# A change to a kernel

A Trainium2 kernel in raw Bass for eight cores. Each change is traced through the code before it is run; then its result is given, and at the end why.

## The inputs

The reference program's inputs, by name, type and shape, before any split over the cores:

~~~text
L0_attn_x: float32 [4, 8192, 1024]
L0_attn_w_in: float32 [128, 1024]
L0_attn_w_out: float32 [1024, 128]
L0_attn_w_gate: float32 [1024, 1024]
L0_attn_b_gate: float32 [1024]
L0_attn_log_decay: float32 [64]
L0_attn_frequency: float32 [64]
L0_attn_coupling: float32 [4, 16, 16]
L0_attn_w_mlp1: float32 [4096, 1024]
L0_attn_b_mlp1: float32 [4096]
L0_attn_w_mlp2: float32 [1024, 4096]
L0_attn_b_mlp2: float32 [1024]
L0_attn_ln1_g: float32 [1024]
L0_attn_ln1_b: float32 [1024]
L0_attn_ln2_g: float32 [1024]
L0_attn_ln2_b: float32 [1024]
L0_ffn_w_gate: int32 [3072, 1024]
L0_ffn_w_up: int32 [3072, 1024]
L0_ffn_w_down: int32 [1024, 3072]
L1_attn_ln_w: float32 [1024]
L1_attn_ln_b: float32 [1024]
L1_attn_tmk: float32 [1024]
L1_attn_tmv: float32 [1024]
L1_attn_tmr: float32 [1024]
L1_attn_decay_w: float32 [1024]
L1_attn_Wk: float32 [1024, 1024]
L1_attn_Wv: float32 [1024, 1024]
L1_attn_Wr: float32 [1024, 1024]
L1_attn_Wo: float32 [1024, 1024]
L1_ffn_U1: float32 [1024, 256]
L1_ffn_V1: float32 [256, 4096]
L1_ffn_b1: float32 [4096]
L1_ffn_U2: float32 [4096, 256]
L1_ffn_V2: float32 [256, 1024]
L1_ffn_b2: float32 [1024]
~~~

## The kernel

This version passes the check below. Parts that the changes do not touch are left out, as marked.

~~~python
import math
import contextlib
import numpy as np
import concourse.bass as bass
import concourse.mybir as mybir
from concourse.bass_utils import run_bass_kernel_spmd
F32 = mybir.dt.float32
BF16 = mybir.dt.bfloat16
I32 = mybir.dt.int32
AF = mybir.ActivationFunctionType
ALU = mybir.AluOpType
D = 1024
TT = 512
NTILE = 9
TW = TT * NTILE
EPS = 1e-5
C0 = (1.0 + EPS) ** -0.5
SC = 1.0 / 127.0
CH = 64
PI2_HI = float(np.float32(math.pi / 2))
# ... lines 21 to 27 stand in the diff
NCOL = 0
for _n, _w in COLS:
    COL[_n] = NCOL
    NCOL += _w
class Own:
    def __init__(self, e, sem):
        self.e, self.sem, self.n = e, sem, 0
    def mark(self, ins):
        ins.then_inc(self.sem, 1)
        self.n += 1
    def wait(self):
        if self.n:
            self.e.wait_ge(self.sem, self.n)
class Places:
    def __init__(self):
        self.n, self.by, self.count = {}, [], []
        self.m, self.pair, self.prev, self.full = {}, [], [], []
        had = {"act": 0, "dve": 0}
        last = {0: None, 1: None}
        def bank(key, by):
            self.n[key] = len(self.by)
            had[by] += 1
            self.by.append(by)
            self.count.append(had[by])
        def duo(key, pair):
            self.m[key] = len(self.pair)
            self.pair.append(pair)
# ... lines 55 to 62 stand in the diff
        bank(("beta2", 0), "dve")
        for g in range(GA, GB):
            if g:
                turn(g + 1)
            for b in range(4):
                if b == 2:
                    if g == 0:
                        turn(1)
                    if g + 1 < GB:
                        bank(("beta", g + 1), "dve")
                        bank(("beta2", g + 1), "dve")
                bank(("gate", g, b, 0), "act")
                bank(("gate", g, b, 1), "act")
                if g == 0 and b == 0:
                    for f in range(4):
                        bank(("fold", f), "act")
                duo(("down", g, b), b % 2)
        for g in range(GB, GC):
            for i in range(32):
                bank(("up", g, i), "act")
            turn(g + 1)
            for b in range(4):
                duo(("down", g, b), b % 2)
        for g in range(GC, GD):
            for i in range(24):
                bank(("gate", g, i), "act")
                bank(("up", g, i), "dve")
            turn(g + 1)
            for b in range(4):
                duo(("down", g, b), b % 2)
        for g in range(GD, GE):
            if g == GD:
                turn(g + 1)
            for i in range(8):
# ... lines 97 to 106 stand in the diff
                for r in range(2):
# ... lines 108 to 115 stand in the diff
            if g > GE:
                for b in range(4):
                    duo(("down", g - 1, b), (g + 1) % 2)
            duo(("q", g), g % 2)
        for b in range(4):
            duo(("down", GEND - 1, b), b % 2)
def put(nc, name, shape, dtype, at):
    return nc.alloc_sbuf_tensor_at(name, shape, dtype, offset=OFF + at)
class Net:
    def __init__(self):
        nc = self.nc = bass.Bass("TRN2", target_bir_lowering=False)
        self.stack = contextlib.ExitStack()
        self.P = Places()
        d = self.d = {}
        for nm, shape in (("xs", [TW, D]), ("cols", [128, NCOL]), ("eye", [128, 128]),
                          ("bgate", [1, D]), ("bmlp2", [1, D]), ("fb2", [1, D]), ("coup", [128, 256]),
                          ("w_in", [128, 8, 128]), ("w_in2", [128, 8, 128]), ("w_outT", [128, D]),
                          ("w_gate", [128, 8, D]), ("w1", [128, 32, 8, 128]), ("w2", [128, 32, D]),
                          ("wk", [128, 8, 8, 128]), ("wv", [128, 8, 8, 128]), ("wr", [128, 8, D]), ("wo", [128, 8, D]),
                          ("u1", [128, 2, 8, 128]), ("v1", [128, 32, 2, 128]), ("u2", [128, 2, 32, 128]),
                          ("v2", [128, 2, D])):
            d[nm] = nc.dram_tensor(nm, shape, F32, kind="ExternalInput").ap()
        for nm, shape in (("wg", [128, 24, 8, 128]), ("wu", [128, 24, 8, 128]), ("wd", [128, 24, D])):
            d[nm] = nc.dram_tensor(nm, shape, I32, kind="ExternalInput").ap()
        d["out"] = nc.dram_tensor("out", [TW - TT, D], F32, kind="ExternalOutput").ap()
        for nm in ("x1", "s1", "s2", "s3"):
            d[nm] = nc.dram_tensor(nm + "_t", [TW, D], F32, kind="Internal").ap()
        d["z2"] = nc.dram_tensor("z2_t", [TW, D], BF16, kind="Internal").ap()
        self.memory()
        self.semaphores()
    def memory(self):
        nc = self.nc
        K = 2048
        def slots(name, shape, first, dtype=BF16):
            return put(nc, name, shape, dtype, K * first)
        self.w_gate = slots("w_gate", [128, 8, D], 64)
        self.w_in = slots("w_in", [128, 8, 128], 56)
        self.w_in2 = slots("w_in2", [128, 8, 128], 57)
# ... lines 154 to 369 left out
class Sync:
# ... lines 371 to 390 left out
        before = GA + t if g < GC else GB + t if g < GD else GC + t if g < GE else GD + t
# ... lines 392 to 439 left out
    def run(self):
# ... lines 441 to 477 left out
            self.load_res(g, 0)
            self.load_res(g, 1)
            if g == GD - 1:
                for b in range(4):
                    self.load_z(GD + 1, b)
            self.load_res(g, 2)
            self.load_res(g, 3)
        for b in range(4):
            self.load_z(GD + 2, b)
        for b in range(4):
            self.load_res(GD + 1, b)
        for g in range(GD + 1, GE):
            if g + 2 < GE:
                for b in range(4):
                    self.load_z(g + 2, b)
            elif g + 2 == GE:
                for b in range(4):
                    self.load_x(GE, b)
            else:
                e.wait_ge(k.mr, 2 * (g - GD))
                e.dma_start(out=k.fb2[:, :], in_=d["fb2"][0:1, :].broadcast_to([128, D])).then_inc(k.s_fb2, 16)
            if g + 1 < GE:
                for b in range(4):
                    self.load_res(g + 1, b)
            else:
                for b in range(4):
                    self.load_x(GE + 1, b)
        for g in range(GE, GEND):
            if g > GE:
                for b in range(4):
                    self.load_res(g - 1, b)
            if g + 2 < GEND:
                for b in range(4):
                    self.load_x(g + 2, b)
        for b in range(4):
            self.load_res(GEND - 1, b)
        for b in range(4):
            k.stored(e, GEND - 1, b)
# ... lines 516 to 524 stand in the diff
            for cc in range(2):
                for b in range(4):
                    if c == 0 and cc == 0:
                        k.z_done(e, g, b)
                    o = TT * cc + 128 * b
                    f = 128 * (2 * c + cc)
                    ins = e.transpose(ps[:, o:o + 128], k.zb[b][:, f:f + 128], k.ident[:, :])
            ins.then_inc(k.pg, 1)
    def beta(self, g):
        k, e = self.k, self.e
        x = k.xnT(g)
        for nm, w in (("beta", k.w_in), ("beta2", k.w_in2)):
            key = (nm, g)
            k.free(e, key)
            if nm == "beta":
                k.emptied(e, ("t", g, 3))
            for c in range(8):
                ins = e.matmul(k.bank(key)[:, :], w[:, c, :], x[:, c, :], start=(c == 0), stop=(c == 7))
            ins.then_inc(k.pg, 1)
    def fold(self):
        k, e = self.k, self.e
        e.wait_ge(k.s_fold, 80)
        for f in range(4):
            key = ("fold", f)
            k.free(e, key)
            c, o = 128 * (f // 2), TT * (f % 2)
            e.matmul(k.bank(key)[:, :], k.cpl[:, c:c + 128], k.wot[:, o:o + TT], start=True,
                     stop=True).then_inc(k.pg, 1)
    def run_a(self):
        k, e = self.k, self.e
        e.wait_ge(k.tab, 1)
        self.turn(0)
        e.wait_ge(k.wA, 32)
        self.beta(0)
        for g in range(GA, GB):
            x = k.xnT(g)
            if g:
                self.turn(g + 1)
# ... lines 563 to 567 left out
            for b in range(4):
                if b == 2:
                    if g == 0:
                        self.turn(1)
# ... lines 572 to 597 left out
    def run_b(self):
        k, e = self.k, self.e
        for g in range(GB, GC):
# ... lines 601 to 610 left out
            self.turn(g + 1)
# ... lines 612 to 624 left out
    def run_c(self):
        k, e = self.k, self.e
        for g in range(GC, GD):
# ... lines 628 to 634 left out
                    k.free(e, key)
                    for c in range(8):
                        ins = e.matmul(k.bank(key)[:, :], k.cw[:, s, c, :], x[:, c, :], start=(c == 0), stop=(c == 7))
                    ins.then_inc(k.pg, 1)
            self.turn(g + 1)
            k.emptied(e, ("up", g, 23))
            for b in range(4):
                key = ("down", g, b)
                k.duo_free(e, key)
                ps = k.duo(key)
                for c in range(24):
                    if g == GC and b == 0 and c % 8 == 0:
                        e.wait_ge(k.s_wd[c // 8], 16)
                    for h in range(2):
                        ins = e.matmul(ps[:, TT * h:TT * h + TT], k.hc[:, c, 128 * b:128 * b + 128],
                                       k.wd[:, c, TT * h:TT * h + TT], start=(c == 0), stop=(c == 23))
                ins.then_inc(k.pd, 1)
    def run_d(self):
        k, e = self.k, self.e
        for g in range(GD, GE):
            mk, mv, mr, sb = k.mixes(g)
            if g == GD:
                self.turn(g + 1)
                e.wait_ge(k.s_wk, 16)
                e.wait_ge(k.s_wv, 16)
            e.wait_ge(k.mk, 2 * (g - GD + 1))
            for i in range(8):
                key = ("k", g, i)
                k.free(e, key)
                for c in range(8):
                    ins = e.matmul(k.bank(key)[:, :], k.wk[:, i, c, :], mk[:, c, :], start=(c == 0), stop=(c == 7))
                ins.then_inc(k.pg, 1)
                if i == 0:
                    e.wait_ge(k.mv, 2 * (g - GD + 1))
                key = ("v", g, i)
                k.free(e, key)
                for c in range(8):
                    ins = e.matmul(k.bank(key)[:, :], k.wv[:, i, c, :], mv[:, c, :], start=(c == 0), stop=(c == 7))
# ... lines 673 to 679 stand in the diff
            e.wait_ge(k.mr, 2 * (g - GD))
            for b in range(4):
                banks = [k.bank(("r", g, b, h)) for h in range(2)]
                for h in range(2):
                    k.free(e, ("r", g, b, h))
                for c in range(8):
                    for h in range(2):
                        ins = e.matmul(banks[h][:, :], mr[:, c, 128 * b:128 * b + 128],
                                       k.wr[:, c, TT * h:TT * h + TT], start=(c == 0), stop=(c == 7))
# ... lines 689 to 694 stand in the diff
                ps = k.duo(key)
                for c in range(8):
                    for h in range(2):
                        ins = e.matmul(ps[:, TT * h:TT * h + TT], sb[:, c, 128 * b:128 * b + 128],
                                       k.wo[:, c, TT * h:TT * h + TT], start=(c == 0), stop=(c == 7))
                ins.then_inc(k.pd, 1)
    def v2(self, g, b):
        k, e = self.k, self.e
        key = ("down", g, b)
        if b == 0:
            e.wait_ge(k.r2, k.P.m["q", g] + 1)
        k.duo_free(e, key)
        ps = k.duo(key)
        for c in range(2):
            for h in range(2):
                ins = e.matmul(ps[:, TT * h:TT * h + TT], k.qb[:, c, 128 * b:128 * b + 128],
                               k.v2[:, c, TT * h:TT * h + TT], start=(c == 0), stop=(c == 1))
        ins.then_inc(k.pd, 1)
    def u2(self, g, j):
        k, e = self.k, self.e
        ps = k.duo(("q", g))
        if j == 0:
            k.duo_free(e, ("q", g))
        k.emptied(e, ("v1", g, j))
        for r in range(2):
            ins = e.matmul(ps[:, TT * r:TT * r + TT], k.u2[:, r, j, :], k.eh[:, j % 8, :],
                           start=(j == 0), stop=(j == 31))
        ins.then_inc(k.pu, 1)
    def rank(self, g):
        k, e = self.k, self.e
        k.emptied(e, ("t", g, 3))
        for r in range(2):
            key = ("p", g, r)
            k.free(e, key)
            for c in range(8):
                ins = e.matmul(k.bank(key)[:, :], k.u1[:, r, c, :], k.xnT0[:, c, :], start=(c == 0), stop=(c == 7))
            ins.then_inc(k.pg, 1)
    def run_e(self):
        k, e = self.k, self.e
        e.wait_ge(k.s_u1, 16)
        self.rank(GE)
        for g in range(GE, GEND):
            k.emptied(e, ("p", g, 1))
            for j in range(32):
                if g == GE and j % 16 == 0:
                    e.wait_ge(k.s_v1[j // 16], 16)
                key = ("v1", g, j)
                k.free(e, key)
                for c in range(2):
                    ins = e.matmul(k.bank(key)[:, :], k.v1[:, j, c, :], k.pb[:, c, :], start=(c == 0), stop=(c == 1))
                ins.then_inc(k.pg, 1)
                if g == GE and j == E_LAG:
# ... lines 747 to 754 stand in the diff
                    self.v2(g - 1, E_V2.index(j))
            if g + 1 < GEND:
                self.rank(g + 1)
            for j in range(32 - E_LAG, 32):
                self.u2(g, j)
        for b in range(4):
            self.v2(GEND - 1, b)
    def run(self):
        self.run_a()
        self.run_b()
        self.run_c()
        self.run_d()
        self.run_e()
class Vector:
    def __init__(self, k, e):
        self.k, self.e, self.own = k, e, Own(e, k.own_dve)
    def st(self, g, b):
        k, e, own = self.k, self.e, self.own
        s = 4 * (g % 3) + b
        x = k.x_of(g, b)
        k.x_loaded(e, g, b)
        own.mark(e.bn_stats(k.p6[:, b, 0, :], x[:, 0:TT]))
        own.mark(e.bn_stats(k.p6[:, b, 1, :], x[:, TT:D]))
        own.wait()
        own.mark(e.bn_aggr(k.pmv[:, s, :], k.p6[:, b, :, :]))
        own.wait()
        if g < GB:
            e.tensor_add(k.pve[:, s, :], k.pmv[:, s, 1:2].broadcast_to([128, 2]), k.ep[:, :]).then_inc(k.vpre, 1)
        else:
            e.tensor_scalar(k.pve[:, s, 0:1], k.pmv[:, s, 1:2], EPS, None, ALU.add).then_inc(k.vpre, 1)
    def nm(self, g, b):
        k, e = self.k, self.e
        s = 4 * (g % 3) + b
        e.wait_ge(k.ppre, k.pre_no(g, b))
        e.tensor_scalar(k.pnm[:, s, :], k.prs[:, s, :], k.pmv[:, s, 0:1], -1.0, ALU.mult, ALU.mult).then_inc(k.nmp, 1)
    def zn(self, g, b):
        k, e = self.k, self.e
        if g < GB:
            self.nm(g, b)
        s = 4 * (g % 3) + b
        e.wait_ge(k.ppre, k.pre_no(g, b))
        if GC + 1 < g < GD:
            e.wait_ge(k.zS[b], 16 * (g - GC - 1))
        if g > 0 and b == 0:
            k.full(e, ("t", g - 1, 3))
        e.tensor_scalar(k.zb[b][:, :], k.x_of(g, b)[:, :], k.pmv[:, s, 0:1], k.prs[:, s, 0:1],
                        ALU.subtract, ALU.mult).then_inc(k.z, 1)
    def pre(self, g):
        self.st(g, 0)
        self.st(g, 1)
        self.zn(g, 0)
        self.st(g, 2)
        self.zn(g, 1)
        self.st(g, 3)
        self.zn(g, 2)
        self.zn(g, 3)
# ... lines 811 to 938 left out
    def run_a(self):
# ... lines 940 to 953 left out
        for g in range(GA, GB):
            n = g + 2
            if n <= GB:
                self.st(n, 0)
                self.st(n, 1)
                self.gp(g, 0)
                self.zn(n, 0)
                self.st(n, 2)
                self.zn(n, 1)
                self.gp(g, 1)
                self.st(n, 3)
                self.zn(n, 2)
                self.eig(g + 1)
                self.zn(n, 3)
# ... lines 968 to 999 left out
    def std(self, g, b):
        k, e, own = self.k, self.e, self.own
        r = k.res_of(g, b)
        e.wait_ge(k.fin, k.fin_no(g, b))
        own.mark(e.bn_stats(k.p6[:, b, 0, :], r[:, 0:TT]))
        own.mark(e.bn_stats(k.p6[:, b, 1, :], r[:, TT:D]))
        own.wait()
        own.mark(e.bn_aggr(k.dmv[:, b, :], k.p6[:, b, :, :]))
        own.wait()
        e.tensor_add(k.dve[:, b, :], k.dmv[:, b, 1:2].broadcast_to([128, 2]), k.ep[:, :]).then_inc(k.vd, 1)
    def nmz(self, g, b):
        k, e = self.k, self.e
        n = 4 * (g - GC) + b
        e.wait_ge(k.pdv, n + 1)
        if g > GC:
            e.wait_ge(k.zd, n - 3)
        e.tensor_scalar(k.dnm[:, b:b + 1], k.drs[:, n, 0:1], k.dmv[:, b, 0:1], -1.0, ALU.mult,
                        ALU.mult).then_inc(k.nmd, 1)
    def run_c(self):
        k = self.k
        for g in range(GC, GD):
            if g > GC:
                self.stp_c(g - 1, 3)
            for i in range(24):
                self.hc(g, i)
                if g > GC:
                    if i == 1:
                        self.post_c(g - 1, 3)
                    if i == 4:
                        self.std(g - 1, 3)
                    if i == 5:
                        self.nmz(g - 1, 3)
                if g + 1 < GD:
                    if i in (8, 11, 14, 17):
                        self.st(g + 1, (i - 8) // 3)
                    if i in (10, 13, 16, 19):
                        self.zn(g + 1, (i - 10) // 3)
# ... lines 1037 to 1040 left out
            for b in range(3):
                if g + 1 == GD and b < 2:
                    for h in range(2):
                        self.mix(GD, "kv"[b], h)
                self.stp_c(g, b)
                self.post_c(g, b)
                self.std(g, b)
                self.nmz(g, b)
# ... lines 1049 to 1065 left out
    def mix(self, g, which, h):
        k, e = self.k, self.e
        out = k.mixes(g)["kvr".index(which)]
        done, scaled = {"k": (k.mk, k.uk), "v": (k.mv, k.uv), "r": (k.mr, k.ur)}[which]
        t = g - GD if which != "r" else g - GD - 1
        e.wait_ge(scaled, 8 * t + 4 * h + 4)
        c = slice(4 * h, 4 * h + 4)
        e.tensor_add(out[:, c, :], out[:, c, :], k.xd[:, c, :]).then_inc(done, 1)
# ... lines 1074 to 1078 left out
        e.tensor_mul(k.kv[i % 2][:, :], k.kf[i % 2][:, :], k.bank(key)[:, :]).then_inc(k.rv, 1)
        cast = 8 * (g - GD - 1) + i - 1
        if cast > 0:
            e.wait_ge(k.ss, cast)
        if i == 0:
            own.wait()
        n = 8 * (g - GD) + i
        e.wait_ge(k.rv, k.P.count[k.P.n[key]])
        e.tensor_tensor_scan(k.ssq[i % 2][:, :], k.dec[:, i:i + 1].broadcast_to([128, TT]), k.kv[i % 2][:, :],
                             k.scol[:, i:i + 1], ALU.mult, ALU.add).then_inc(k.sc, 1)
        e.wait_ge(k.sc, n + 1)
        own.mark(e.tensor_copy(k.scol[:, i:i + 1], k.ssq[i % 2][:, TT - 1:TT]))
    def ro(self, g, b):
        k, e = self.k, self.e
        key = ("down", g, b)
        k.emptied(e, ("r", g, b, 1))
        k.duo_full(e, key)
        r = k.rbuf[b]
        e.tensor_mul(r[:, :], r[:, :], k.duo(key)[:, :]).then_inc(k.r2, 1)
    def y_d(self, g, b):
        k, e = self.k, self.e
        n = 4 * (g - GD) + b
        e.wait_ge(k.r2, k.P.m["down", g, b] + 1)
        k.res_loaded(e, g, b)
        r = k.rbuf[b]
        e.scalar_tensor_tensor(r[:, :], k.res[b][:, :], k.drs[:, n, 1:2], r[:, :], ALU.mult,
                               ALU.add).then_inc(k.ya, 1)
    def stp_d(self, g, b):
        self.e.wait_ge(self.k.ya, 4 * (g - GD - 1) + b + 1)
        self.stp(g, b, self.k.rbuf[b])
    def post_d(self, g, b):
        self.post(g, b, self.k.rbuf[b])
    def run_d(self):
        k, e, own = self.k, self.e, self.own
        g = GD
        self.stp_c(g - 1, 3)
        for i in range(8):
            self.state(g, i)
# ... lines 1117 to 1133 stand in the diff
            n = g + 2
            if g > GD + 1:
# ... lines 1136 to 1141 stand in the diff
                        self.y_d(g - 1, 3)
                    if i == 1:
                        self.stp_d(g - 1, 3)
                    if i == 2:
                        self.post_d(g - 1, 3)
                if i == 3:
                    self.mix(g, "r", 0)
                if i == 5:
                    self.mix(g, "r", 1)
            if n == GE:
                self.st(n, 0)
                self.st(n, 1)
            if g + 1 < GE:
                self.difference(g + 1)
                self.mix(g + 1, "k", 0)
            else:
                self.ev_turn(GE)
            if n == GE:
                self.zn(n, 0)
                self.zn(n, 1)
            self.ro(g, 0)
            self.y_d(g, 0)
            if g + 1 < GE:
                self.mix(g + 1, "k", 1)
            self.stp_d(g, 0)
            if g + 1 < GE:
                self.mix(g + 1, "v", 0)
            self.ro(g, 1)
            self.post_d(g, 0)
            self.y_d(g, 1)
            if g + 1 < GE:
                self.mix(g + 1, "v", 1)
            self.stp_d(g, 1)
            if n == GE:
                self.st(n, 2)
                self.zn(n, 2)
            self.ro(g, 2)
            self.post_d(g, 1)
            self.y_d(g, 2)
            self.stp_d(g, 2)
            if n == GE:
                self.st(n, 3)
                self.zn(n, 3)
    def y_e(self, g, b):
        k, e = self.k, self.e
        key = ("down", g, b)
        k.duo_full(e, key)
        e.tensor_add(k.ye[b][:, :], k.duo(key)[:, :], k.fb2[:, :]).then_inc(k.r2, 1)
        e.wait_ge(k.r2, k.P.m[key] + 1)
        self.stp(g, b, k.ye[b])
    def rank(self, g):
        k, e = self.k, self.e
        for r in range(2):
            key = ("p", g, r)
            k.full(e, key)
            e.tensor_copy(k.pb[:, r, :], k.bank(key)[:, :]).then_inc(k.rv, 1)
    def post_e(self, g, b):
        self.post(g, b, self.k.ye[b])
    def run_e(self):
        k, e, own = self.k, self.e, self.own
        for g in range(GE, GEND):
            n = g + 1
            if g == GE:
                self.ro(g - 1, 3)
                self.rank(g)
                self.y_d(g - 1, 3)
                self.post_d(g - 1, 2)
                self.stp_d(g - 1, 3)
                self.post_d(g - 1, 3)
                e.wait_ge(k.s_fb2, 16)
            more = n < GEND
            if more:
# ... lines 1214 to 1230 stand in the diff
            if more:
                self.ev_turn(n)
            if g > GE:
                self.y_e(g - 1, 3)
                self.post_e(g - 1, 3)
                k.duo_full(e, ("down", g - 1, 3))
            if more:
                self.rank(n)
            key = ("q", g)
            e.wait_ge(k.pu, 32 * (g - GE + 1))
            ps = k.duo(key)
            e.tensor_copy(k.qb[:, :, :].rearrange("p r f -> p (r f)"), ps[:, :]).then_inc(k.r2, 1)
        self.y_e(GEND - 1, 0)
        for b in range(1, 4):
            self.y_e(GEND - 1, b)
            self.post_e(GEND - 1, b - 1)
        self.post_e(GEND - 1, 3)
    def run(self):
        self.run_a()
        self.run_b()
        self.run_c()
        self.run_d()
        self.run_e()
class Scalar:
    def __init__(self, k, e):
        self.k, self.e, self.own = k, e, Own(e, k.own_act)
    def ev_turn(self, g):
        k, e = self.k, self.e
        x = k.xnT(g)
        gain, bias = (k.g1, k.ln1b) if g < GB else (k.gd, k.lnb)
        for c in range(4):
            key = ("t", g, c)
            k.full(e, key)
            if c == 0 and g > GD and g < GE:
                e.wait_ge(k.mk, 2 * (g - GD))
                e.wait_ge(k.mv, 2 * (g - GD))
                if g > GD + 1:
# ... lines 1268 to 1270 left out
            self.own.mark(e.activation(x[:, f, :], ps[:, 0:TT], AF.Identity, bias=bias[:, f:f + 1],
                                       scale=gain[:, f:f + 1]))
            e.activation(x[:, f + 1, :], ps[:, TT:2 * TT], AF.Identity, bias=bias[:, f + 1:f + 2],
                         scale=gain[:, f + 1:f + 2]).then_inc(k.ra, 1)
# ... lines 1275 to 1285 left out
    def fin_block(self, g, b):
        k, e = self.k, self.e
        s = 4 * (g % 2) + b
        if GC <= g < GD:
            e.wait_ge(k.r2, k.P.m["down", g, b] + 1)
        elif g < GC:
            e.wait_ge(k.pst, k.fin_no(g, b))
        else:
            e.wait_ge(k.pst, k.fin_no(g, b) - 36)
        r = k.res_of(g, b)
        e.activation(r[:, :], r[:, :], AF.Identity, bias=k.qnm[:, s:s + 1], scale=1.0).then_inc(k.fin, 1)
        self.store(g, b)
    def z_d(self, g, b):
        k, e = self.k, self.e
        n = 4 * (g - GC) + b
        e.wait_ge(k.nmd, n + 1)
        if b == 0:
            k.full(e, ("t", g + 1, 3))
        z = k.z_of(g, b)
        e.activation(z[:, :], k.res_of(g, b)[:, :], AF.Identity, bias=k.dnm[:, b:b + 1],
                     scale=k.drs[:, n, 0:1]).then_inc(k.zd, 1)
        e.wait_ge(k.zd, n + 1)
        rows = k.d["z2"][128 * n:128 * n + 128, :]
        e.dma_start(out=rows, in_=z[:, :]).then_inc(k.zS[b], 16)
    def fold(self):
        k, e = self.k, self.e
        for f in range(4):
# ... lines 1313 to 1316 left out
            e.activation(w[:, o:o + TT], k.bank(key)[:, :], AF.Copy, bias=0.0, scale=1.0).then_inc(k.ra, 1)
    def run_a(self):
# ... lines 1319 to 1322 left out
        e.activation(k.mag[:, 0:1], k.ld, AF.Sigmoid, bias=0.0, scale=1.0).then_inc(k.trig, 1)
        e.activation(k.dec, k.dw, AF.Sigmoid, bias=0.0, scale=1.0).then_inc(k.trig, 1)
        e.activation(k.sm[:, 0:1], k.fr, AF.Sin, bias=0.0, scale=0.5).then_inc(k.trig, 1)
        e.wait_ge(k.ang, 1)
        e.activation(k.sm[:, 1:2], k.sm[:, 2:3], AF.Sin, bias=0.0, scale=1.0).then_inc(k.trig, 1)
        e.wait_ge(k.drv, 5)
        self.ev_turn(0)
        for g in range(GA, GB):
            if g and g + 1 < GB:
                self.ev_turn(g + 1)
            for b in range(4):
# ... lines 1334 to 1337 left out
                for h in range(2):
                    key = ("gate", g, b, h)
                    k.full(e, key)
                    e.activation(k.gbuf[b % 2][:, TT * h:TT * h + TT], k.bank(key)[:, :], AF.Sigmoid, bias=0.0,
                                 scale=1.0).then_inc(k.ra, 1)
# ... lines 1343 to 1348 left out
                e.activation(x[:, :], x[:, :], AF.Identity, bias=k.pnm[:, s, 1:2],
                             scale=k.prs[:, s, 1:2]).then_inc(k.xl, 1)
    def run_b(self):
        k, e = self.k, self.e
        for g in range(GB, GC):
            for i in range(32):
# ... lines 1355 to 1359 left out
                e.activation(h, k.bank(key)[:, :], AF.Silu, bias=k.b1[:, i:i + 1], scale=1.0).then_inc(k.ra, 1)
                if i == 3 and g > GB:
                    self.fin_block(g - 1, 3)
            for b in range(3):
                self.fin_block(g, b)
    def run_c(self):
        k, e = self.k, self.e
        for g in range(GC, GD):
            for i in range(24):
# ... lines 1369 to 1372 left out
                e.activation(k.sg[i % 2][:, :], k.bank(key)[:, :], AF.Silu, bias=0.0, scale=SC).then_inc(k.ra, 1)
                if i == 3:
                    self.fin_block(g - 1, 3)
                if i == 6 and g > GC:
                    self.z_d(g - 1, 3)
            if g == GD - 1:
                self.ev_turn(GD)
                self.scale(GD, "k", 0, 8)
                self.scale(GD, "v", 0, 8)
            for b in range(3):
                self.fin_block(g, b)
                self.z_d(g, b)
    def scale(self, g, which, c0, c1):
        k, e = self.k, self.e
        out = k.mixes(g)["kvr".index(which)]
        nom, sem = {"k": (k.nomk, k.uk), "v": (k.nomv, k.uv), "r": (k.nomr, k.ur)}[which]
        if c0 == 0:
            e.wait_ge(k.dd, 2 * (g - GD + 1))
        for c in range(c0, c1):
            e.activation(out[:, c, :], k.dif[:, c, :], AF.Copy, bias=0.0, scale=nom[:, c:c + 1]).then_inc(sem, 1)
    def k_out(self, g, i):
        k, e = self.k, self.e
        key = ("k", g, i)
        k.full(e, key)
        if i >= 2:
            k.emptied(e, ("v", g, i - 2))
        elif g > GD:
            k.emptied(e, ("v", g - 1, i + 6))
        e.activation(k.kf[i % 2][:, :], k.bank(key)[:, :], AF.Copy, bias=0.0, scale=1.0).then_inc(k.ra, 1)
    def cast(self, g, i):
        k, e = self.k, self.e
        e.wait_ge(k.sc, 8 * (g - GD) + i + 1)
        e.activation(k.mixes(g)[3][:, i, :], k.ssq[i % 2][:, :], AF.Copy, bias=0.0, scale=1.0).then_inc(k.ss, 1)
    def sig(self, g, b):
        k, e = self.k, self.e
        if g > GD + 1:
            e.wait_ge(k.pst, k.fin_no(g - 1, b) - 36)
        for h in range(2):
            key = ("r", g, b, h)
            k.full(e, key)
            e.activation(k.rbuf[b][:, TT * h:TT * h + TT], k.bank(key)[:, :], AF.Sigmoid, bias=0.0,
                         scale=1.0).then_inc(k.ra, 1)
    def run_d(self):
        g = GD
        self.ev_turn(g + 1)
        for i in range(8):
# ... lines 1419 to 1446 stand in the diff
            self.sig(g, 1)
            if more:
# ... lines 1449 to 1455 stand in the diff
        for g in range(GE, GEND):
            for j in range(32):
                key = ("v1", g, j)
                k.full(e, key)
                m = 32 * (g - GE) + j
                if m >= 8:
                    e.wait_ge(k.pu, m - 7)
# ... lines 1463 to 1470 stand in the diff
                    self.fin_block(g - 1, (j - 14) // 6)
        self.fin_block(GEND - 2, 3)
        for b in range(4):
            self.fin_block(GEND - 1, b)
    def run(self):
        self.run_a()
        self.run_b()
        self.run_c()
        self.run_d()
        self.run_e()
class Pool:
    def __init__(self, k, e):
        self.k, self.e, self.own = k, e, Own(e, k.own_pool)
    def rs(self, g, b):
        k, e = self.k, self.e
        s = 4 * (g % 3) + b
        w = 2 if g < GB else 1
        e.wait_ge(k.vpre, k.pre_no(g, b))
        e.tensor_tensor(k.prs[:, s, 0:w], k.pve[:, s, 0:w], k.half[:, 0:w], ALU.pow).then_inc(k.ppre, 1)
    def rd(self, g, b):
        k, e = self.k, self.e
        n = 4 * (g - GC) + b
        e.wait_ge(k.vd, n + 1)
        e.tensor_tensor(k.drs[:, n, :], k.dve[:, b, :], k.half[:, :], ALU.pow).then_inc(k.pdv, 1)
    def rq(self, g, b):
        k, e = self.k, self.e
        s = 4 * (g % 2) + b
        e.wait_ge(k.vpost, k.fin_no(g, b))
        e.tensor_tensor(k.qrs[:, s:s + 1], k.qve[:, s:s + 1], k.half[:, 0:1], ALU.pow).then_inc(k.ppost, 1)
    def load(self, dst, src, sem):
        self.e.dma_start(out=dst, in_=src).then_inc(sem, 16)
    def add_a(self, g, b):
        k, e = self.k, self.e
        x = k.x_of(g, b)
        e.wait_ge(k.xl, 4 * g + b + 1)
        e.wait_ge(k.r2, k.P.m["down", g, b] + 1)
        e.tensor_add(x[:, :], x[:, :], k.gbuf[b % 2][:, :]).then_inc(k.pa, 1)
# ... lines 1508 to 1563 left out
    def run_b(self):
# ... lines 1565 to 1576 left out
        for g in range(GB, GC):
# ... lines 1578 to 1586 left out
            self.rq(g, 0)
            self.add_b(g, 2)
            self.rq(g, 1)
            self.add_b(g, 3)
            self.rq(g, 2)
            self.rq(g, 3)
    def run_c(self):
# ... lines 1594 to 1597 left out
        for g in range(GC, GD):
            if g > GC:
                self.rq(g - 1, 3)
# ... lines 1601 to 1608 left out
                self.load(k.wk[:, :, :, :], d["wk"][:, :, :, :], k.s_wk)
                k.full(e, ("up", g, 7))
                self.load(k.wv[:, :, :, :], d["wv"][:, :, :, :], k.s_wv)
                k.full(e, ("up", g, 11))
                self.load(k.wr[:, :, :], d["wr"][:, :, :], k.s_wr)
                k.full(e, ("up", g, 15))
                self.load(k.wo[:, :, :], d["wo"][:, :, :], k.s_wo)
            for b in range(3):
                self.rq(g, b)
                self.rd(g, b)
    def run_d(self):
        k, e, d = self.k, self.e, self.k.d
        self.rq(GD - 1, 3)
        self.rd(GD - 1, 3)
        for g in range(GD + 1, GE):
            if g > GD + 1:
                self.rq(g - 1, 3)
            if g + 2 == GE:
                self.rs(GE, 0)
                self.rs(GE, 1)
            if g + 1 == GE:
                k.full(e, ("k", g, 1))
                self.load(k.u1[:, :, :, :], d["u1"][:, :, :, :], k.s_u1)
                k.full(e, ("k", g, 5))
                self.load(k.v1[:, 0:16, :, :], d["v1"][:, 0:16, :, :], k.s_v1[0])
                k.full(e, ("k", g, 7))
                self.load(k.v1[:, 16:32, :, :], d["v1"][:, 16:32, :, :], k.s_v1[1])
                k.full(e, ("v", g, 7))
                self.load(k.u2[:, :, :, :], d["u2"][:, :, :, :], k.s_u2)
                self.load(k.v2[:, :, :], d["v2"][:, :, :], k.s_v2)
            self.rq(g, 0)
            self.rq(g, 1)
            if g + 2 == GE:
                self.rs(GE, 2)
            self.rq(g, 2)
            if g + 2 == GE:
                self.rs(GE, 3)
    def run_e(self):
        for g in range(GE, GEND):
            if g == GE:
                self.rq(g - 1, 3)
            if g + 1 < GEND:
                for b in range(4):
                    self.rs(g + 1, b)
            if g > GE:
                for b in range(4):
                    self.rq(g - 1, b)
        for b in range(4):
            self.rq(GEND - 1, b)
    def run(self):
        self.run_a()
        self.run_b()
        self.run_c()
        self.run_d()
        self.run_e()
def build_fused():
    k = Net()
    blk = k.stack.enter_context(k.nc.Block())
    @blk.tensor
    def _(e):
        Tensor(k, e).run()
    @blk.vector
    def _(e):
        Vector(k, e).run()
    @blk.scalar
    def _(e):
        Scalar(k, e).run()
    @blk.gpsimd
    def _(e):
        Pool(k, e).run()
    @blk.sync
    def _(e):
        Sync(k, e).run()
    k.stack.close()
    return k.nc
def stage_s(W):
    W = np.asarray(W)
    o, i = W.shape[0] // 128, W.shape[1] // 128
    return np.ascontiguousarray(W.reshape(o, 128, i, 128).transpose(3, 0, 2, 1))
def stage_t(W):
    W = np.asarray(W)
    i = W.shape[1] // 128
    return np.ascontiguousarray(W.reshape(W.shape[0], i, 128).transpose(2, 1, 0))
def stage_cols(v):
    return np.ascontiguousarray(np.asarray(v).reshape(-1, 128).T)
_NCS = {}
def _get_nc(name, fn):
    if name not in _NCS:
# ... lines 1697 to 1755 left out
~~~

## The check

Each version is built for the chip and then run in the instruction-level simulator with its race detector on. The run must end, and the outputs must be finite and agree with the reference within bounds. A version can fail by a data race, a semaphore race, a deadlock, NaN or inf, wrong values, a read of memory that it has not written, or a refusal by the build. The simulator fills memory that was never written with NaN and refuses most reads of bytes that still belong to an earlier tile. The race detector takes semaphore waits and drains, with what follows from them, as order. Queue order serves between TensorE's matmuls and transposes, except in the row-tile case below; on another engine it does not order a compute instruction's write after an earlier compute instruction's read, whatever the distance. It also counts as data races, when nothing orders them, two engines on one PSUM bank and 32-partition quadrant, reads included; two matmuls from different row tiles of one tiling mode into one bank and quadrant; and two Pool instructions in which different Q7 cores both read or both write the same 16 partitions, the cores being counted from each operand's start partition. A wait on an engine's compute instruction covers its earlier compute instructions. Most reads of SBUF or PSUM bytes last written under another tensor's name are refused, padding included.

## Change 1, to the kernel above

~~~diff
--- before.py
+++ after.py
@@ -21,7 +21,7 @@
 PI2_LO = math.pi / 2 - PI2_HI
 OFF = 16512
 GA, GB, GC, GD, GE, GEND = 0, 9, 18, 27, 36, 44
-E_TURN, E_LAG, E_V2 = 24, 4, (6, 12, 18, 27)
+E_TURN, E_LAG, E_V2 = (23, 26), 4, (6, 12, 18, 28)
 COLS = (("b1", 32), ("ln1g", 8), ("ln1b", 8), ("ln2g", 8), ("ln2b", 8), ("lnw", 8), ("lnb", 8), ("tmk", 8),
         ("tmv", 8), ("tmr", 8), ("dw", 8), ("fb1", 32), ("flag", 1), ("ld", 1), ("fr", 1))
 COL = {}
@@ -55,8 +55,8 @@
             self.prev.append(last[pair])
             self.full.append(sum(key[0] == "down" for key in self.m))
             last[pair] = self.m[key]
-        def turn(g):
-            for c in range(4):
+        def turn(g, part=0, of=1):
+            for c in range(4 // of * part, 4 // of * (part + 1)):
                 bank(("t", g, c), "act" if g < GB or GD <= g < GE else "dve")
         turn(0)
         bank(("beta", 0), "dve")
@@ -97,10 +97,11 @@
                 bank(("k", g, i), "act")
                 bank(("v", g, i), "dve")
             if g > GD:
-                turn(g + 1)
                 for b in range(4):
                     bank(("r", g, b, 0), "act")
                     bank(("r", g, b, 1), "act")
+                    if b == 0:
+                        turn(g + 1)
                     duo(("down", g, b), b % 2)
         for g in range(GE, GEND):
             if g == GE:
@@ -108,8 +109,8 @@
                     bank(("p", g, r), "dve")
             for j in range(32):
                 bank(("v1", g, j), "act")
-                if j == E_TURN and g + 1 < GEND:
-                    turn(g + 1)
+                if j in E_TURN and g + 1 < GEND:
+                    turn(g + 1, E_TURN.index(j), 2)
             if g + 1 < GEND:
                 for r in range(2):
                     bank(("p", g + 1, r), "dve")
@@ -516,9 +517,9 @@
 class Tensor:
     def __init__(self, k, e):
         self.k, self.e = k, e
-    def turn(self, g):
-        k, e = self.k, self.e
-        for c in range(4):
+    def turn(self, g, part=0, of=1):
+        k, e = self.k, self.e
+        for c in range(4 // of * part, 4 // of * (part + 1)):
             key = ("t", g, c)
             k.free(e, key)
             ps = k.bank(key)[:, :].bitcast(BF16)
@@ -673,7 +674,6 @@
                 ins.then_inc(k.pg, 1)
             if g == GD:
                 continue
-            self.turn(g + 1)
             if g == GD + 1:
                 e.wait_ge(k.s_wr, 16)
                 e.wait_ge(k.s_wo, 16)
@@ -689,6 +689,7 @@
                         if c == 7:
                             ins.then_inc(k.pg, 1)
                 if b == 0:
+                    self.turn(g + 1)
                     e.wait_ge(k.ss, 8 * (g - GD))
                 key = ("down", g, b)
                 k.duo_free(e, key)
@@ -747,8 +748,8 @@
                     e.wait_ge(k.s_u2, 16)
                 if j >= E_LAG:
                     self.u2(g, j - E_LAG)
-                if j == E_TURN and g + 1 < GEND:
-                    self.turn(g + 1)
+                if j in E_TURN and g + 1 < GEND:
+                    self.turn(g + 1, E_TURN.index(j), 2)
                 if g > GE and j in E_V2:
                     if g == GE + 1 and j == E_V2[0]:
                         e.wait_ge(k.s_v2, 16)
@@ -1117,17 +1118,15 @@
             if i == 0:
                 self.post_c(g - 1, 3)
             if i == 1:
-                self.std(g - 1, 3)
-            if i == 2:
-                self.nmz(g - 1, 3)
                 self.difference(g + 1)
+            if i == 3:
+                self.mix(g + 1, "k", 0)
             if i == 4:
-                self.mix(g + 1, "k", 0)
+                self.mix(g + 1, "k", 1)
             if i == 5:
-                self.mix(g + 1, "k", 1)
+                self.mix(g + 1, "v", 0)
             if i == 6:
-                self.mix(g + 1, "v", 0)
-        self.mix(g + 1, "v", 1)
+                self.mix(g + 1, "v", 1)
         own.wait()
         own.mark(e.tensor_mul(k.scol[:, :], k.scol[:, :], k.flag[:, 0:1].broadcast_to([128, 8])))
         for g in range(GD + 1, GE):
@@ -1136,6 +1135,11 @@
                 self.ro(g - 1, 3)
             for i in range(8):
                 self.state(g, i)
+                if g == GD + 1:
+                    if i == 0:
+                        self.std(GD - 1, 3)
+                    if i == 1:
+                        self.nmz(GD - 1, 3)
                 if g > GD + 1:
                     if i == 0:
                         self.post_d(g - 1, 2)
@@ -1214,17 +1218,19 @@
                 self.st(n, 0)
                 self.st(n, 1)
                 self.zn(n, 0)
-                self.st(n, 2)
-                self.zn(n, 1)
-                self.st(n, 3)
             if g > GE:
                 self.y_e(g - 1, 0)
             if more:
+                self.st(n, 2)
+                self.zn(n, 1)
+            if g > GE:
+                self.post_e(g - 1, 0)
+                self.y_e(g - 1, 1)
+            if more:
+                self.st(n, 3)
                 self.zn(n, 2)
                 self.zn(n, 3)
             if g > GE:
-                self.post_e(g - 1, 0)
-                self.y_e(g - 1, 1)
                 self.post_e(g - 1, 1)
                 self.y_e(g - 1, 2)
                 self.post_e(g - 1, 2)
@@ -1419,28 +1425,31 @@
             self.k_out(g, i)
             if i == 0:
                 self.fin_block(g - 1, 3)
-            if i in (3, 4):
-                self.scale(g + 1, "k", 4 * i - 12, 4 * i - 8)
-            if i in (5, 6):
-                self.scale(g + 1, "v", 4 * i - 20, 4 * i - 16)
-        self.z_d(g - 1, 3)
+            if i in (2, 3):
+                self.scale(g + 1, "k", 4 * i - 8, 4 * i - 4)
+            if i in (4, 5):
+                self.scale(g + 1, "v", 4 * i - 16, 4 * i - 12)
         for g in range(GD + 1, GE):
             more = g + 1 < GE
             for i in range(8):
                 self.k_out(g, i)
                 if i:
                     self.cast(g, i - 1)
-                if i < 4:
-                    self.scale(g, "r", 2 * i, 2 * i + 2)
+                if i < 5:
+                    self.scale(g, "r", (0, 1, 3, 4, 6)[i], (1, 3, 4, 6, 8)[i])
+                if g == GD + 1 and i == 4:
+                    self.z_d(GD - 1, 3)
                 if g > GD + 1:
-                    if i == 1:
+                    if i == 0:
+                        self.fin_block(g - 1, 1)
+                    if i == 2:
                         self.fin_block(g - 1, 2)
-                    if i == 4:
+                    if i == 5:
                         self.fin_block(g - 1, 3)
             self.cast(g, 7)
+            self.sig(g, 0)
             if more:
                 self.ev_turn(g + 1)
-            self.sig(g, 0)
             if more:
                 self.scale(g + 1, "k", 0, 8)
                 self.scale(g + 1, "v", 0, 4)
@@ -1449,7 +1458,6 @@
                 self.scale(g + 1, "v", 4, 8)
             self.fin_block(g, 0)
             self.sig(g, 2)
-            self.fin_block(g, 1)
             self.sig(g, 3)
     def run_e(self):
         k, e = self.k, self.e
@@ -1463,8 +1471,8 @@
                 e.activation(k.eh[:, j % 8, :], k.bank(key)[:, :], AF.Gelu_apprx_tanh, bias=k.fb1[:, j:j + 1],
                              scale=1.0).then_inc(k.ra, 1)
                 if j == 3 and g == GE:
-                    self.fin_block(g - 1, 2)
-                    self.fin_block(g - 1, 3)
+                    for b in (1, 2, 3):
+                        self.fin_block(g - 1, b)
                 if j == 3 and g > GE + 1:
                     self.fin_block(g - 2, 3)
                 if g > GE and j in (14, 20, 26):
~~~

### Trace

1. Hunks in order.
 - Constants: `E_TURN` becomes `(23, 26)`, and the last `E_V2` becomes 28.
 - `Places.turn`: takes `part, of`, bank keys `("t", g, c)`.
 - Places D: `turn(g + 1)` moves after the two `r` banks of b = 0.
 - Places E: the turn is split over j = 23 and 26.
 - `Tensor.turn` and its calls in D and E: the same moves, with `pg` increments.
 - Vector D: `std`/`nmz` of (GD-1, 3) move into GD+1 (`vd`, `nmd`); `difference` and the mixes shift (`dd`, `mk`, `mv`).
 - Vector E: `st`, `zn`, `y_e` and `post_e` are interleaved anew (`vpre`, `z`, `r2`, `vpost`).
 - Scalar D: `scale` slices, `z_d(GD-1, 3)`, `fin_block(g, 1)` and `sig(g, 0)` move (`uk`, `uv`, `ur`, `zd`, `fin`, `ra`).
 - Scalar E: the j = 3 group takes `fin_block` 1, 2, 3.

2. Turn split. `range(4 // of * part, 4 // of * (part + 1))` gives 0..3 for (0, 1), 0..1 for (0, 2), 2..3 for (1, 2). Places and Tensor hold the same expression. In E both use `E_TURN.index(j)` after v1 j, so bank numbers and `pg` numbers agree. Vector's `ev_turn(n)` takes c = 0..3 in the same order, and no other "dve" bank stands between the halves. `E_V2.index(28)` is 3, and 28 < 32. This numbering is consistent.

3. Does the moved turn in D keep the "act" counts? Places: k 0..7 are act, then r(0,0), r(0,1), t0..t3, r(1,0). Scalar: `k_out` 0..7, `self.sig(g, 0)`, `ev_turn(g + 1)`, `self.sig(g, 1)`. The orders match. For g = GE-1 the turn is "dve": v 0..7, then t, as Vector does with `self.ev_turn(GE)`. Tensor needs nothing from behind that turn to finish it: `sig(g, 0)` empties the r banks before Scalar reaches `ev_turn`. Closed by that order.

4. D group GD: can a mix wait on a scale that comes too late? Scalar issues k slices 0..3 at i = 2 (4*2-8 = 0), 4..7 at i = 3; v 0..3 at i = 4, 4..7 at i = 5. Vector needs `uk` 12 after state(3), 16 after state(4), `uv` 12 after state(5), 16 after state(6). Each scale precedes by an index. The first scale waits `dd` 4 from `difference` after state(1), and state(1) needs only `k_out` 1. No cycle.

5. r slices in GD+1 onward: (0,1), (1,3), (3,4), (4,6), (6,8) cover 0..7 once. `ur` reaches 8t+4 at i = 2, used by Vector after state(3); 8t+8 at i = 4, used after state(5). Closed.

6. `std`, `nmz`, `z_d` of (GD-1, 3). Vector raises `vd` to 36 after state(GD+1, 0). Pool waits there at the start of its `run_d` with `rd(GD - 1, 3)`, and raises `pdv`; Vector's `nmz` after state(1) takes it, and Scalar's `z_d` at i = 4 waits `nmd` 36. Up to Scalar's i = 4, nothing needs `zd` 36 in the printed lines. Which buffer `z_of(GD-1, 3)` is, and what `load_res(GD+1, 3)` waits on, are left out; that access stays unsettled.

7. `fin_block` order in D: (g, 0) in group g, then (g, 1), (g, 2), (g, 3) at i = 0, 2, 5 of the next; the last group leaves 1, 2, 3 for E's j = 3. The `fin` numbering stays monotone. (g-1, 2) at i = 2 waits `pst` of `post_d(g-1, 2)`, which Vector does after state(g, 0); (g-1, 3) at i = 5 needs `post_d` after state(g, 2). Both are reachable, since state(2) needs `cast(g, 0)`, done at i = 1.

8. Vector E, first trip g = GE = 36, n = 37: the `g > GE` parts are skipped, so the order is st 0, 1, zn 0, st 2, zn 1, st 3, zn 2, zn 3. Pool at this trip: `rq(35, 3)`, then `rs(37, 0..3)`, and no `rq(g - 1, b)` loop. Vector's `stp_d(35, 3)` is ahead of the st calls and feeds `rq(35, 3)`. This trip runs.

9. Second trip, g = 37, n = 38. Vector's new order: `st(38,0)`, `st(38,1)`, `zn(38,0)`, `y_e(36,0)`, `st(38,2)`, `zn(38,1)`, `post_e(36,0)`, `y_e(36,1)`, `st(38,3)`, `zn(38,2)`, ... Pool is untouched by the diff:
 `for b in range(4): self.rs(g + 1, b)` and only then `for b in range(4): self.rq(g - 1, b)`.
 Question: does a Vector step before `st(38,3)` need a Pool step after `rs(38,3)`?
 `rs(38,3)` begins `e.wait_ge(k.vpre, k.pre_no(g, b))`; `vpre` is raised only by the last instruction of `st`, once per call. At this point `st(38,3)` has not been issued, so Pool stands there.
 `rq(36,0)` is behind it in Pool's stream and is the printed writer of `qrs` with `.then_inc(k.ppost, 1)`.
 `post_e(36,0)` calls `post(36, 0, k.ye[0])`. The body of `post` is left out. `stp` precedes `rq` (`rq` waits `vpost`), and `post` is what completes the normalisation that `fin_block` awaits through `pst`; `qrs` from `rq` has no other printed consumer. So `post` must wait `ppost` for block (36,0).

10. The old order checked for contrast: all four st calls came before `y_e(g - 1, 0)`, and `post_e(g - 1, 0)` came after `zn(n, 3)`. There Pool could finish rs 0..3 and go on to rq. In the new order Vector sits in `post_e(36,0)` waiting for `rq(36,0)`; Pool sits in `rs(38,3)` waiting for `st(38,3)`, which is behind `post_e(36,0)` on Vector. The big-picture page gives each engine its own instruction stream synchronised only by semaphores, so neither wait can be passed over. The cycle closes, whatever the timing.

11. Can an earlier surplus of `vpre` let `rs(38,3)` through? Vector calls `st` once per (g, b), and nothing else printed raises `vpre`. A threshold that `st(38,2)` already met would leave `rs(38,3)` unordered with the `pve` slot it reads. No escape there.

12. Remaining E places, briefly. The banks of Tensor's t0, t1 after v1 23 would need Vector at `ev_turn` to be emptied, which follows `post_e(g-1, 2)`; `v2` b = 2 is at j = 18, so this order would be sound on its own. Scalar's three `fin_block` calls at j = 3, g = GE, wait on posts that Vector does before `rank`-dependent work; Vector has no need there of v1 3. These close.

13. Weighing. The certain fault on the second E trip is the circular wait between Vector's `post_e(36,0)` and Pool's `rs(38,3)`, resting on the unseen but near-forced `ppost` wait in `post`. The only earlier open item is the late `z_d(GD-1, 3)` against unseen buffer waits, a mere possibility. The forecast is a run that stops with Vector, Pool, and then the others waiting.

Verdict before the run: it deadlocks (chance of passing: 4 in 100).

### Result

The version deadlocked.

~~~text
DeadlockException: Deadlock detected!
simulate(): machine quiescent with 5 timeline(s) still parked — deadlock:
  Core 0: DVE waits for PL, PL waits for DVE.
  Core 0: DVE is stuck at I-22971 (EventSemaphore, just before kernel.py:841): rs_post (Sem210) is 104 and must be >= 105. PL I-28414 (TensorTensor, kernel.py:1507) would add 1, but comes 3 instructions after I-28411, where PL is stuck; 31 more instructions would add to it.
  Core 0: PL is stuck at I-28411 (EventSemaphore, just before kernel.py:1497): var_pre (Sem207) is 119 and must be >= 120. DVE I-22990 (TensorScalarPtr, kernel.py:785) would add 1, but comes 19 instructions after I-22971, where DVE is stuck; 20 more instructions would add to it.
  Core 0: PE is stuck at I-16222 (EventSemaphore, just before kernel.py:711): dve_pair (Sem193) is 142 and must be >= 143. DVE I-22976 (TensorTensor, kernel.py:1193) would add 1, but comes 5 instructions after I-22971, where DVE is stuck; 37 more instructions would add to it.
  Core 0: ACT is stuck at I-26852 (EventSemaphore, just before kernel.py:1302): post (Sem212) is 68 and must be >= 69. DVE I-22974 (TensorScalarPtr, kernel.py:844) would add 1, but comes 3 instructions after I-22971, where DVE is stuck; 31 more instructions would add to it.
  Core 0: SP is stuck at I-29315 (EventSemaphore, just before kernel.py:395): z_dve (Sem194) is 118 and must be >= 119. DVE I-22992 (TensorScalarPtr, kernel.py:801) would add 1, but comes 21 instructions after I-22971, where DVE is stuck; 21 more instructions would add to it.
~~~

## Trying a fix

Step 9 found this fault: DVE in post_e(36,0) lacks rs_post 105, which rq(36,0) adds three instructions behind PL's stop in rs(38,3), which lacks var_pre 120. PE, ACT and SP wait behind DVE. The repair must order Pool like Vector: rq(0) before rs(3), rs(3) before rq(2).

~~~diff
--- before.py
+++ after.py
@@ -1656,10 +1656,9 @@
             if g == GE:
                 self.rq(g - 1, 3)
-            if g + 1 < GEND:
-                for b in range(4):
+            for b in range(5):
+                if b < 4 and g + 1 < GEND:
                     self.rs(g + 1, b)
-            if g > GE:
-                for b in range(4):
-                    self.rq(g - 1, b)
+                if b > 0 and g > GE:
+                    self.rq(g - 1, b - 1)
         for b in range(4):
             self.rq(GEND - 1, b)
~~~

Pool now runs rs 0, rs 1, rq 0, rs 2, rq 1, rs 3, rq 2, rq 3, which is the order of Vector's st and y_e calls, so every step's input precedes the Vector step that needs its result. Both counters keep their order, and the first and last trips keep theirs. The risk is a race that the stop hid, likeliest at the late z_d(GD-1, 3) or at buffers in left-out lines; the chance allows for it. Chance of passing: 80 in 100.

The patched version passed the check.

The run confirms that the stop is gone and that no race or wrong value showed behind it, the late `z_d(GD-1, 3)` included; the patched version was not run on a chip. The patch cures the fault. It keeps all of the change's moves and adds no wait: only Pool's order differs. The run of the patched version reports no second fault. No run tested the change's other hunks alone.

## Why change 1 failed

The rule is that engines wait for one another only through semaphores, and each works through its own stream in order, so the orders of two streams that serve each other must not close a circle of waits. It comes from the code's waits and from the Trainium skill's big-picture page.

Before the change all four `st(n, b)` stood ahead of `y_e(g - 1, 0)`, so Pool could finish its rs calls before Vector needed an rq result. A chip would hang on the same waits (not run).

The trace in hindsight. The verdict was right, and step 9 decided it. It rested on the left-out body of `post`; the rs_post wait in the message settles that, and the var_pre wait settles step 11's surplus.

Step 4: "state(1) needs only `k_out` 1" is false, since its `tensor_mul` also reads the v bank, `k.bank(key)[:, :]`. The conclusion stands.

Step 12: "posts that Vector does before `rank`-dependent work" is false for two of the three: `self.rank(g)` stands ahead of `self.post_d(g - 1, 2)` and `self.post_d(g - 1, 3)`.

Step 6's doubt about `z_d(GD-1, 3)` raised no stop before this one, and the patched version keeps those lines and passes.

To carry over. When a consumer is moved ahead of a producer on one engine, check the order in which the helper engine serves the two: if it must serve the later producer before the moved consumer, the two streams lock.
